# A change to a kernel

A Trainium2 kernel in raw Bass. Each change is traced through the code before it is run; then its result is given, and at the end why.

## The inputs

From the reference program:

~~~python
kernel_name = 'mk_seq_preln_d1_jaxref_r4_e393f2'
~~~

The reference program's inputs, by name, type and shape:

~~~text
L0_attn_x: float32 [32, 512, 256]
L0_attn_W_dq: float32 [64, 256]
L0_attn_W_uq: float32 [256, 64]
L0_attn_W_dkv: float32 [64, 256]
L0_attn_W_uk: float32 [256, 64]
L0_attn_W_uv: float32 [256, 64]
L0_attn_W_o: float32 [256, 256]
L0_ffn_weight: float32 [256, 256]
L0_ffn_aux_weight1: float32 [256, 256]
L0_ffn_aux_weight2: float32 [256, 256]
L0_ffn_bias: float32 [256]
~~~

## The kernel

This version passes the check below. Parts that the changes do not touch are left out, as marked.

~~~python
from contextlib import ExitStack
import concourse.bass as bass
from concourse import mybir
F32 = mybir.dt.float32
BF16 = mybir.dt.bfloat16
ALU = mybir.AluOpType
ACT = mybir.ActivationFunctionType
P = 128
NH, HS = 16, 16
HQ = 4
# ... lines 11 to 28 stand in the diff
def block_kernel(nc, x, w_down, w_uq, w_uqT, w_uk, w_dq, w_uv, w_oT, w_1T, w_a1, w_a2, bias, out):
    NB, T, C = x.shape
    NT = T // P
    CT = C // P
    L = w_uk.shape[1]
    SCALE = float(HS) ** -0.5
    assert (NT, CT, L) == (4, 2, 64)
    def known(k):
        return isinstance(k, int)
    def fills(k):
        return [f[2] for f in FILLS if not (f[2][0] == "A" and known(k) and k == NB - 1)
                and not (f[2][0] == "D" and known(k) and k == 0)]
    def fill_no(k, name):
        if known(k) and k == -1:
            return A_FILLS.index(name)
        base = len(A_FILLS)
        if known(k) and k == 0:
            return base + fills(0).index(name)
        base += len(fills(0))
# ... lines 48 to 53 stand in the diff
    def wait_apart(eng, sem, value, passed):
        eng.wait_ge(sem, value)
        if not known(value):
            eng.sem_inc(passed, 1)
    with ExitStack() as ctx:
        def sb(name, shape, dt=F32):
            return ctx.enter_context(nc.sbuf_tensor(name, shape, dt))
        def pb(name, shape, dt=F32):
            return ctx.enter_context(nc.psum_tensor(name, shape, dt))
        def sem(name):
            return ctx.enter_context(nc.semaphore(name))
        wd = sb("wd", [P, CT, P])
        wuq = sb("wuq", [P, CT, L])
        wuk = sb("wuk", [P, CT, L])
        wdq = sb("wdq", [L, C])
        wuv = sb("wuv", [P, CT, L])
        woT = sb("woT", [P, CT, C])
        w1T = sb("w1T", [P, CT, C])
        wa1 = sb("wa1", [P, CT, C])
        wa2 = sb("wa2", [P, CT, C])
        gqk = sb("gqk", [L, L])
        m1T = sb("m1T", [P, CT, C])
        wf = sb("wf", [P, CT, C])
        wq = sb("wq", [P, C])
        wk = sb("wk", [P, C])
        wv = sb("wv", [P, C])
        bias_b = sb("bias_b", [P, 2, C])
        ident = sb("ident", [P, P])
# ... lines 82 to 87 stand in the diff
        stats = sb("stats", [P, NT, 6])
        mv = sb("mv", [P, NT, 2])
        ve = sb("ve", [P, NT])
        rstd = sb("rstd", [P, NT])
        shift = sb("shift", [P, NT])
        nshift = sb("nshift", [P, NT])
# ... lines 94 to 109 stand in the diff
        yb = sb("yb", [P, NT, C])
        x1 = sb("x1", [P, NT, C])
        stats2 = sb("stats2", [P, NT, 6])
        mv2 = sb("mv2", [P, NT, 2])
        ve2 = sb("ve2", [P, NT])
        rstd2 = sb("rstd2", [P, NT])
        shift2 = sb("shift2", [P, NT])
        nshift2 = sb("nshift2", [P, NT])
# ... lines 118 to 124 stand in the diff
        pv_ps = pb("pv_ps", [P, T])
# ... lines 126 to 135 stand in the diff
        r_in = sem("r_in")
        stat1, mv1 = sem("stat1"), sem("mv1")
        pool1 = sem("pool1")
        xn_ok = sem("xn_ok")
# ... lines 140 to 145 stand in the diff
        s_full = sem("s_full")
        s_read = sem("s_read")
        neg = sem("neg")
        max_in = [sem(f"max_in{i}") for i in range(2)]
        st_full = sem("st_full")
        exp_ok = sem("exp_ok")
        pv_ok = sem("pv_ok")
        yT_ok = sem("yT_ok")
        rden_ok = sem("rden_ok")
        x1_ok = sem("x1_ok")
        stat2, mv2_ok = sem("stat2"), sem("mv2_ok")
        pool2 = sem("pool2")
        xn2_ok = sem("xn2_ok")
# ... lines 159 to 165 stand in the diff
            step(-1, 3, 1)
            for s in range(4):
                step(0, s, 0)
            with eng.Fori(0, (NB - 4) // 2) as i:
                for odd in range(2):
                    for s in range(4):
                        step(i * 2 + 1 + odd, s, 1 - odd)
            for k in range(NB - 3, NB):
                for s in range(4):
                    step(k, s, k % 2)
            step(NB, 0, 0)
            tail()
        def has(k, s):
            if not known(k):
                return True, True, True
            n = 4 * k + s
            return 0 <= n - 1 < NQ * NB, 0 <= n < NQ * NB, 0 <= n + 1 < NQ * NB
        def has_pv(k, s):
            return not known(k) or 0 <= 4 * k + s - 2 < NQ * NB
        def has_batch(b):
            return not known(b) or 0 <= b < NB
        def jobs(k):
            if not known(k):
                return True, True
            return 0 <= k < NB - 1, 1 <= k < NB
        def step_fills(k, s, u):
# ... lines 192 to 197 stand in the diff
                wait(sp, xn_ok, b)
                sp.dma_start(xin[:], x[b].rearrange("(t p) c -> p t c", p=P)).then_inc(x_in, 16)
            def load_res(b):
                sp.dma_start(xres[:], x[b].rearrange("(t p) c -> p t c", p=P)).then_inc(r_in, 16)
            def stack_parts(b, par, which):
                stack, order = ((qs, Q_PART), (ks, K_PART))[which]
                if which == 0:
# ... lines 205 to 215 stand in the diff
                sp.dma_start(out[b, 2 * f * P:2 * (f + 1) * P, :].rearrange("(t p) c -> p t c", p=P),
# ... lines 217 to 230 stand in the diff
            def step(k, s, par):
                _, mt, _ = has(k, s)
                a, d = jobs(k)
                if s == 0 and mt:
                    if has_batch(k + 2):
                        load_x(k + 2)
                    if d:
                        load_res(k - 1)
                if s == 1 and a:
                    stack_parts(k + 1, 1 - par, 0)
                if mt:
                    max_rows(k, s, par)
                if s == 1 and a:
                    stack_parts(k + 1, 1 - par, 1)
# ... lines 245 to 247 left out
            def tail():
                load_res(NB - 1)
                store(NB - 1, 0)
                store(NB - 1, 1)
                for f in range(2):
                    sp.wait_ge(xo_out[f], 16 + 16 * NB)
            programme(sp, prelude, step, tail)
        @block.gpsimd
        def _(pool):
            passed = pool_passed
# ... lines 258 to 286 stand in the diff
                nc.gpsimd.tensor_scalar(ve_[:], mean_var[:, :, 1], 1.0, EPS, ALU.mult, ALU.add)\
                    .then_inc(chain, 1)
                pool.wait_ge(chain, b * 4 + 1)
                nc.gpsimd.tensor_tensor(rstd_[:], ve_[:], half[:], ALU.pow).then_inc(chain, 1)
                pool.wait_ge(chain, b * 4 + 2)
                nc.gpsimd.tensor_tensor(shift_[:], mean_var[:, :, 0], rstd_[:], ALU.mult).then_inc(chain, 1)
                wait_apart(pool, chain, b * 4 + 3, passed)
                nc.gpsimd.tensor_scalar(nshift_[:], shift_[:], -1.0, 1.0, ALU.mult, ALU.mult)\
                    .then_inc(chain, 1)
                wait_apart(pool, chain, b * 4 + 4, passed)
                for t in range(NT):
                    last = nc.gpsimd.tensor_scalar(into[:, t, :], src[:, t, :], rstd_[:, t:t + 1],
                                                   nshift_[:, t:t + 1], ALU.mult, ALU.add)
                last.then_inc(ok, 1)
            def norm1(b):
                norm(b, xin, xn, mv, mv1, pool1, xn_ok, (ve, rstd, shift, nshift))
            def norm2(b):
                norm(b, x1, xn2, mv2, mv2_ok, pool2, xn2_ok, (ve2, rstd2, shift2, nshift2))
# ... lines 305 to 326 stand in the diff
                pool.wait_ge(emptied, fill_no(k, f"D y{t}") + 1)
                if t == 0:
                    pool.wait_ge(r_in, b * 16 + 16)
                nc.gpsimd.tensor_tensor(x1[:, t, :], yb[:, t, :], xres[:, t, :], ALU.add)\
                    .then_inc(x1_ok, 1)
# ... lines 332 to 338 stand in the diff
                a, d = jobs(k)
                n = k * 4 + s
# ... lines 341 to 353 stand in the diff
                        add_ffn(k - 1, 1)
            def tail():
                for t in range(NT):
                    add_residual(NB, t)
                norm2(NB - 1)
                add_ffn(NB - 1, 0)
                add_ffn(NB - 1, 1)
# ... lines 361 to 390 stand in the diff
                pair = (n - 1) * PAIRS + u
                act.wait_ge(st_full, pair + 1)
                wait(act, pv_ok, (n - 2) * 3 + (1, 1, 2, 2, 3)[u])
                nc.scalar.activation(probs[u][:], st_ps[:, (s + 1 + u) % 2, :, :], ACT.Exp, scale=SCALE)\
                    .then_inc(exp_ok, 1)
            def outputs(k, s, n):
                act.wait_ge(pv_ok, (n - 2) * 3 + 3)
                if s == 2 and jobs(k)[1]:
                    act.wait_ge(filled, fill_no(k, "D y3") + 1)
# ... lines 400 to 448 stand in the diff
        @block.vector
        def _(dve):
            passed = dve_passed
            def prep(i, dst, src):
                dve.wait_ge(prep_mm, i + 1)
                nc.vector.tensor_copy(dst, src).then_inc(prep_out, 1)
            def statistics(src, tiles, st_, done):
                for t in tiles:
                    last = nc.vector.bn_stats(st_[:, t, :], src[:, t, :])
                if tiles[-1] == NT - 1:
                    last.then_inc(done, 1)
            def aggregate(b, st_, done, mean_var, ok):
                wait_apart(dve, done, b + 1, passed)
                for t in range(NT):
                    last = nc.vector.bn_aggr(mean_var[:, t, :], st_[:, t, :])
                last.then_inc(ok, 1)
            def stats1(b):
# ... lines 466 to 487 stand in the diff
                nc.vector.tensor_tensor(yb[:, t, :].rearrange("p (h d) -> p h d", h=NH), y[:, :, 0:HS],
                                        rden[:, t % 2, :].unsqueeze(2).to_broadcast([P, NH, HS]), ALU.mult)\
                    .then_inc(emptied, 1)
            def stats2_(b, tiles):
                dve.wait_ge(x1_ok, b * NT + (tiles[-1] + 1))
# ... lines 493 to 539 stand in the diff
            programme(dve, prelude, step, tail)
        @block.tensor
        def _(pe):
            mm = nc.tensor.matmul
            def prelude():
                pe.wait_ge(w_in, 16 * N_W)
                pe.wait_ge(consts, 1)
                for c in range(CT):
                    last = mm(st_ps[0:L, 0, 0, 0:L], wuq[:, c, :], wuk[:, c, :], start=c == 0, stop=c == CT - 1)
                last.then_inc(prep_mm, 1)
                pe.wait_ge(prep_out, 1)
                mm(st_ps[L:P, 0, 1, 0:C], gqk[:], wdq[:], start=True, stop=True).then_inc(prep_mm, 1)
# ... lines 552 to 562 stand in the diff
                        last = mm(s_ps[:, 0, C * m:C * (m + 1)], m1T[:, c, P * m:P * (m + 1)], wa2[:, c, :],
# ... lines 564 to 611 stand in the diff
                q, sp_, pair = (s - 1) % NQ, (1 - par if s == 0 else par), (k * 4 + (s - 1)) * PAIRS + u
                if u == 0:
                    pe.wait_ge(max_in[(s - 1) % 2], k * 32 + (16 * (s // 2 + 1) if s % 2 else 16 * (s // 2)))
                wait(pe, exp_ok, pair - 1)
                for bank in range(2):
                    to = st_ps[:, (s + 1 + u) % 2, bank, :]
                    at_diagonal, masks = {0: (to[:, 0:P], 1), 1: (to[:, 0:2 * P], 2), 2: (
                        to.rearrange("p (x y) -> p x y", x=2)[:, :, 0:P], 2)}[u // 2]
                    mm(at_diagonal, ident_b[:], after[:, 0:masks, :], start=True, stop=False,
                       skip_group_check=True)
# ... lines 622 to 639 stand in the diff
                u = {0: 1, 1: 3, 2: 4}[tiles[0]]
                pe.wait_ge(exp_ok, n * PAIRS + (u + 1))
                if tiles[0] == 0:
                    wait(pe, yT_ok, n)
                for j in tiles:
                    for hh in range(HQ):
                        u, bank, at = next((u, b_, a_) for u in range(PAIRS) for b_, a_, h_, j_ in pair_parts(u)
                                           if (h_, j_) == (hh, j))
                        last = mm(pv_ps[32 * hh:32 * (hh + 1), P * j:T], vv[vp][:, j, HQ * q + hh, :],
                                  probs[u][:, bank, at:at + T - P * j], start=j == 0, stop=j == 2,
                                  skip_group_check=True)
                last.then_inc(pv_ok, 1)
            def step(k, s, par):
                st, _, ss = has(k, s)
                for u in range(PAIRS):
                    if st:
# ... lines 656 to 671 stand in the diff
                for name in D_FILLS:
                    fill(NB, name, 0)
            programme(pe, prelude, step, tail)
def pair_parts(u):
    if u < 2:
        return [(b, 0, 2 * u + b, 0) for b in range(2)]
    if u < 4:
# ... lines 679 to 690 stand in the diff
    import concourse.bacc as bacc
    from concourse.bass_utils import run_bass_kernel_spmd
    x, w_dq, w_uq, w_dkv, w_uk, w_uv, w_o, w1, a1, a2, bias = (np.asarray(a) for a in (
        L0_attn_x, L0_attn_W_dq, L0_attn_W_uq, L0_attn_W_dkv, L0_attn_W_uk, L0_attn_W_uv, L0_attn_W_o,
        L0_ffn_weight, L0_ffn_aux_weight1, L0_ffn_aux_weight2, L0_ffn_bias))
    lat, c = w_dq.shape
    def spread(w):
        return np.ascontiguousarray(w.reshape(lat, 8, 2, HS).transpose(0, 2, 3, 1).reshape(lat, c))
    arrays = {
        "x": x, "w_down": np.concatenate([w_dq, w_dkv]).T, "w_uq": w_uq, "w_uqT": spread(w_uq.T), "w_uk": w_uk,
        "w_dq": spread(w_dq), "w_uv": w_uv, "w_oT": w_o.T, "w_1T": w1.T, "w_a1": a1, "w_a2": a2, "bias": bias,
# ... lines 702 to 704 left out
    args = [nc.dram_tensor(name, a.shape, mybir.dt.from_np(a.dtype), kind="ExternalInput").ap()
            for name, a in arrays.items()]
    out = nc.dram_tensor("out", x.shape, F32, kind="ExternalOutput").ap()
# ... lines 708 to 710 left out
~~~

## The check

Each version is built for the chip and then run in the instruction-level simulator with its race detector on. The run must end, and the outputs must be finite and agree with the reference within bounds. A version can fail by a data race, a semaphore race, a deadlock, NaN or inf, wrong values, a read of memory that it has not written, or a refusal by the build. The simulator fills memory that was never written with NaN and refuses most reads of bytes that still belong to an earlier tile.

## Change 1, to the kernel above

~~~diff
--- before.py
+++ after.py
@@ -11,18 +11,23 @@
 NQ = NH // HQ
 PARTS = 6
 ROWS = PARTS * HS
+K_ST = ROWS + 3
 Q_PART = (0, 0, 1, 1, 0, 2)
 K_PART = (0, 1, 0, 1, 2, 0)
 PAIRS = 5
-UNITS = 10
+UNITS = 9
+HALF = P // 2
 EPS = 1e-5
 MASKED = -3.0e38
 FILLS = (
-    (0, 0, "A xT0"), (0, 1, "A xT1"), (0, 2, "M 0"), (0, 3, "A down"), (0, 4, "A qk0"),
-    (1, 0, "A qk1"), (1, 1, "A qk2"), (1, 2, "A qk3"), (1, 2, "M 1"), (1, 3, "D y0"), (1, 4, "D y1"),
-    (2, 0, "D y2"), (2, 1, "D y3"), (2, 2, "M 2"), (2, 3, "A v0"), (2, 4, "A v1"),
-    (3, 1, "D xT0"), (3, 2, "D xT1"), (3, 2, "M 3"), (3, 3, "D f0"), (3, 4, "D f1"),
+    (0, 0, "A xT0"), (0, 1, "A xT1"), (0, 2, "A down"), (0, 3, "M 0"), (0, 3, "A qk0"), (0, 4, "A qk1"),
+    (1, 0, "A qk2"), (1, 1, "A qk3"), (1, 2, "A v0"), (1, 3, "M 1"), (1, 3, "D y0"), (1, 4, "D y1"),
+    (2, 0, "D y2"), (2, 1, "D y3"), (2, 2, "M 2"), (2, 3, "A v1"),
+    (3, 1, "D xT0"), (3, 2, "D xT1"), (3, 3, "M 3"), (3, 3, "D f0"), (3, 4, "D f1"),
 )
+SPLIT_SLOTS = [(0, 4), (1, 0), (1, 1), (1, 2)]
+MID_SLOTS = [(1, 0), (1, 1), (1, 2), (1, 3)]
+LOW_SLOTS = [(1, 0), (1, 1), (1, 2), (1, 3)]
 Y_SLOTS = [f[:2] for f in FILLS if f[2][:3] == "D y"]
 A_FILLS = [f[2] for f in FILLS if f[2][0] == "A"]
 D_FILLS = [f[2] for f in FILLS if f[2][0] == "D"]
@@ -48,6 +53,9 @@
         if known(k) and k == NB:
             return base + len(FILLS) * (NB - 2) + len(fills(NB - 1)) + D_FILLS.index(name)
         return (k - 1) * len(FILLS) + base + fills(k).index(name)
+    def second_bank(k, name):
+        return (known(k) and (k == -1 and A_FILLS.index(name) % 2 == 1
+                              or k == NB and D_FILLS.index(name) % 2 == 1))
     def wait(eng, sem, value):
         if not known(value) or value > 0:
             eng.wait_ge(sem, value)
@@ -82,6 +90,7 @@
         ident_b = sb("ident_b", [P, P], BF16)
         causal = sb("causal", [P, T])
         after = sb("after", [P, 2, P], BF16)
+        ones = sb("ones", [ROWS, NH * T * 3 // ROWS], BF16)
         half = sb("half", [P, NT])
         xin = sb("xin", [P, NT, C])
         xres = sb("xres", [P, NT, C])
@@ -94,16 +103,19 @@
         xn = sb("xn", [P, NT, C])
         xnT = sb("xnT", [P, CT, T])
         downT = sb("downT", [P, T])
-        part = [[sb(f"{n}part{i}", [P, 2, T], BF16) for i in range(3)] for n in "qk"]
+        qk = [sb(f"qk{j}", [P, T]) for j in range(4)]
+        qpart = [sb(f"qpart{i}", [P, T // HALF, 2, HALF], BF16) for i in range(3)]
+        kpart = [sb(f"kpart{i}", [P, 2, T], BF16) for i in range(3)]
         rest = [[sb(f"{n}rest{g}", [P, T]) for g in range(2)] for n in "qk"]
-        qs = [sb(f"qs{i}", [P, NH, T], BF16) for i in range(2)]
+        qs = [sb(f"qs{i}", [P, NH // 2, T // HALF, 2, HALF], BF16) for i in range(2)]
         ks = [sb(f"ks{i}", [P, NH, T], BF16) for i in range(2)]
         vv = [sb(f"vv{i}", [P, NT, NH, 32]) for i in range(2)]
-        mx = sb("mx", [P, NQ, NT, HQ])
-        scrap = sb("scrap", [P, 2, T])
-        nm = sb("nm", [P, 2, NT, 3, HQ], BF16)
-        nr = sb("nr", [P, 2, 2, NT, HQ])
-        nmT = sb("nmT", [3 * HQ, 2, T], BF16)
+        NM = HQ // 2 * (T // HALF)
+        mx = sb("mx", [P, NQ, NM])
+        scrap = sb("scrap", [P, 2, T], BF16)
+        nm = sb("nm", [P, 2, 3, NM], BF16)
+        nr = sb("nr", [P, 2, 2, NM])
+        nmT = sb("nmT", [3 * NM, 2, P], BF16)
         probs = [sb(f"probs{u}", [P, 2, T]) for u in range(PAIRS)]
         yT = sb("yT", [P, NQ, T])
         rden = sb("rden", [P, 2, NH])
@@ -118,7 +130,6 @@
         xn2 = sb("xn2", [P, NT, C])
         xn2T = sb("xn2T", [P, CT, T])
         hb = sb("hb", [P, 2, 2, C])
-        th = sb("th", [P, 2, 2, C])
         xo = sb("xo", [P, 2, 2, C])
         st_ps = pb("st_ps", [P, 2, 2, T])
         s_ps = pb("s_ps", [P, 2, T])
@@ -126,10 +137,14 @@
         sh_ps = pb("sh_ps", [P, T])
         sh_bf = sh_ps[:].bitcast(BF16)
         w_in = sem("w_in")
+        f_in = sem("f_in")
         dve_passed = sem("dve_passed")
         pool_passed = sem("pool_passed")
+        pe_passed = sem("pe_passed")
         consts = sem("consts")
         tri0 = sem("tri0")
+        padded = sem("padded")
+        ones_in = sem("ones_in")
         prep_mm = sem("prep_mm")
         prep_out = sem("prep_out")
         x_in = sem("x_in")
@@ -140,6 +155,7 @@
         filled = sem("filled")
         emptied = sem("emptied")
         hi_ok = sem("hi_ok")
+        rest_ok = sem("rest_ok")
         mid_ok = sem("mid_ok")
         low_ok = sem("low_ok")
         stacked = sem("stacked")
@@ -159,7 +175,7 @@
         th_ok = sem("th_ok")
         xo_ok = sem("xo_ok")
         xo_out = [sem(f"xo_out{i}") for i in range(2)]
-        N_W = 12
+        N_W, N_F = 7, 5
         block = ctx.enter_context(nc.Block())
         def programme(eng, prelude, step, tail):
             prelude()
@@ -192,6 +208,12 @@
             if known(k) and k in (-1, NB):
                 return []
             return [f[2] for f in FILLS if f[:2] == (s, u) and f[2] in fills(k)]
+        def bank(k, name):
+            return pv_ps if second_bank(k, name) else sh_ps
+        def part(which, i, g):
+            return (qpart[i][:, :, g, :], kpart[i][:, g, :])[which]
+        def as_part(which, v):
+            return (v.rearrange("p (j q) -> p j q", q=HALF), v)[which]
         @block.sync
         def _(sp):
             def load_x(b):
@@ -205,11 +227,11 @@
                     wait(sp, st_full, (b - 1) * (PAIRS * NQ))
                 for r, p in sorted(enumerate(order), key=lambda a: a[1]):
                     sp.wait_ge((hi_ok, mid_ok, low_ok)[p], b * 4 + 2 * (which + 1))
-                    sp.dma_start(stack[par][HS * r:HS * (r + 1), :, :], part[which][p][:])\
+                    sp.dma_start(stack[par][HS * r:HS * (r + 1)], (qpart, kpart)[which][p][:])\
                         .then_inc(stacked, 16)
             def max_rows(k, s, par):
                 sp.wait_ge(emptied, fill_no(k, f"M {s}") + 1)
-                sp.dma_start(qs[par][ROWS:ROWS + 3, HQ * s:HQ * (s + 1), :], nmT[:, s % 2, :])\
+                sp.dma_start(qs[par][ROWS:ROWS + 3, 2 * s:2 * (s + 1)], nmT[:, s % 2, :])\
                     .then_inc(max_in[s % 2], 16)
             def store(b, f):
                 sp.wait_ge(xo_ok, b * 2 + (f + 1))
@@ -217,14 +239,18 @@
                              xo[:, f]).then_inc(xo_out[f], 16)
             def prelude():
                 load_x(0)
-                for dst, src in ((wd, w_down), (wuq, w_uq), (wuk, w_uk), (wuv, w_uv), (woT, w_oT),
-                                 (w1T, w_1T), (wa1, w_a1), (wa2, w_a2)):
+                for dst, src in ((wuq, w_uq), (wuk, w_uk), (wuv, w_uv), (woT, w_oT), (wd, w_down)):
                     sp.dma_start(dst[:], src.rearrange("(t p) n -> p t n", p=P)).then_inc(w_in, 16)
                 sp.dma_start(wdq[:], w_dq).then_inc(w_in, 16)
-                for t in range(2):
-                    sp.dma_start(bias_b[:, t, :], bias.partition_broadcast(P)).then_inc(w_in, 16)
                 sp.wait_ge(consts, 1)
                 sp.dma_start(wq[0:L, :], w_uqT).then_inc(w_in, 16)
+                for dst, src in ((w1T, w_1T), (wa1, w_a1), (wa2, w_a2)):
+                    sp.dma_start(dst[:], src.rearrange("(t p) n -> p t n", p=P)).then_inc(f_in, 16)
+                for t in range(2):
+                    sp.dma_start(bias_b[:, t, :], bias.partition_broadcast(P)).then_inc(f_in, 16)
+                sp.wait_ge(padded, 1)
+                for i in range(2):
+                    sp.dma_start(ks[i][ROWS:K_ST], ones[:]).then_inc(ones_in, 16)
                 load_x(1)
                 stack_parts(0, 0, 0)
                 stack_parts(0, 0, 1)
@@ -258,29 +284,24 @@
             def prelude():
                 for t in (wk, wv, wq, ident, ident_b, causal, after):
                     nc.gpsimd.memset(t[:], 0.0)
-                for i in range(2):
-                    for t in (qs[i], ks[i], vv[i]):
-                        nc.gpsimd.memset(t[:], 0.0)
                 nc.gpsimd.memset(half[:], -0.5).then_inc(tri0, 1)
                 pool.wait_ge(tri0, 1)
-                for i in range(2):
-                    nc.gpsimd.memset(ks[i][ROWS:ROWS + 3, :, :], 1.0).then_inc(tri0, 1)
-                    pool.wait_ge(tri0, i + 2)
-                for i in range(2):
-                    nc.gpsimd.memset(vv[i][:, :, :, HS:HS + 1], 1.0)
                 for t in (ident, ident_b):
                     nc.gpsimd.affine_select(out=t[:], in_=t[:], compare_op=ALU.not_equal, fill=1.0, base=0,
                                             pattern=[[-1, P]], channel_multiplier=1)
                 nc.gpsimd.affine_select(out=after[:], in_=after[:], compare_op=ALU.is_ge, fill=MASKED, base=0,
-                                        pattern=[[0, 2], [1, P]], channel_multiplier=-1)
-                tri = causal[:, T - P:T]
-                nc.gpsimd.affine_select(out=tri, in_=tri, compare_op=ALU.is_ge, fill=MASKED, base=0,
-                                        pattern=[[-1, P]], channel_multiplier=1).then_inc(consts, 1)
+                                        pattern=[[0, 2], [1, P]], channel_multiplier=-1).then_inc(tri0, 1)
+                for a in range(2):
+                    tri = causal[HALF * a:HALF * (a + 1), T - HALF:T]
+                    pool.wait_ge(tri0, 2 + a)
+                    nc.gpsimd.affine_select(out=tri, in_=tri, compare_op=ALU.is_ge, fill=MASKED, base=0,
+                                            pattern=[[-1, HALF]], channel_multiplier=1)\
+                        .then_inc((tri0, consts)[a], 1)
+                pool.wait_ge(consts, 1)
+                norm1(0)
                 for f in range(2):
                     pool.sem_inc(xo_out[f], 16)
-                norm1(0)
-                for j in range(4):
-                    low(0, j)
+                norm1(1)
             def norm(b, src, into, mean_var, done, chain, ok, tmp):
                 ve_, rstd_, shift_, nshift_ = tmp
                 wait_apart(pool, done, b + 1, passed)
@@ -305,22 +326,22 @@
             def low(b, j):
                 which, g = j // 2, j % 2
                 pool.wait_ge(mid_ok, b * 4 + (j + 1))
-                nc.gpsimd.tensor_tensor(part[which][2][:, g, :], rest[which][g][:], part[which][1][:, g, :],
+                nc.gpsimd.tensor_tensor(part(which, 2, g), as_part(which, rest[which][g][:]), part(which, 1, g),
                                         ALU.subtract).then_inc(low_ok, 1)
             def negate(n, s):
                 i = s % 2
-                m = mx[:, s, :, :]
+                m = mx[:, s, :]
                 wait_apart(pool, s_read, n * UNITS + UNITS, passed)
-                nc.gpsimd.tensor_scalar(nm[:, i, :, 0, :], m, -1.0, 1.0, ALU.mult, ALU.mult).then_inc(neg, 1)
+                nc.gpsimd.tensor_scalar(nm[:, i, 0], m, -1.0, 1.0, ALU.mult, ALU.mult).then_inc(neg, 1)
                 pool.wait_ge(neg, n * 5 + 1)
-                nc.gpsimd.tensor_tensor(nr[:, i, 0], m, nm[:, i, :, 0, :], ALU.add).then_inc(neg, 1)
+                nc.gpsimd.tensor_tensor(nr[:, i, 0], m, nm[:, i, 0], ALU.add).then_inc(neg, 1)
                 wait_apart(pool, neg, n * 5 + 2, passed)
-                nc.gpsimd.tensor_scalar(nm[:, i, :, 1, :], nr[:, i, 0], -1.0, 1.0, ALU.mult, ALU.mult)\
+                nc.gpsimd.tensor_scalar(nm[:, i, 1], nr[:, i, 0], -1.0, 1.0, ALU.mult, ALU.mult)\
                     .then_inc(neg, 1)
                 pool.wait_ge(neg, n * 5 + 3)
-                nc.gpsimd.tensor_tensor(nr[:, i, 1], nr[:, i, 0], nm[:, i, :, 1, :], ALU.add).then_inc(neg, 1)
+                nc.gpsimd.tensor_tensor(nr[:, i, 1], nr[:, i, 0], nm[:, i, 1], ALU.add).then_inc(neg, 1)
                 wait_apart(pool, neg, n * 5 + 4, passed)
-                nc.gpsimd.tensor_scalar(nm[:, i, :, 2, :], nr[:, i, 1], -1.0, 1.0, ALU.mult, ALU.mult)\
+                nc.gpsimd.tensor_scalar(nm[:, i, 2], nr[:, i, 1], -1.0, 1.0, ALU.mult, ALU.mult)\
                     .then_inc(neg, 1)
             def add_residual(k, t):
                 b = k - 1
@@ -332,7 +353,7 @@
             def add_ffn(b, f):
                 pool.wait_ge(th_ok, b * 2 + (f + 1))
                 pool.wait_ge(xo_out[f], b * 16 + 16)
-                nc.gpsimd.tensor_tensor(xo[:, f], x1[:, 2 * f:2 * f + 2, :], th[:, f], ALU.add)\
+                nc.gpsimd.tensor_tensor(xo[:, f], x1[:, 2 * f:2 * f + 2, :], hb[:, f], ALU.add)\
                     .then_inc(xo_ok, 1)
             def step(k, s, par):
                 st, mt, _ = has(k, s)
@@ -341,13 +362,13 @@
                 for u in range(PAIRS):
                     if u == 0 and mt:
                         negate(n, s)
-                    if a and s == 1 and u < 4:
-                        low(k + 1, u)
+                    if a and (s, u) in LOW_SLOTS:
+                        low(k + 1, LOW_SLOTS.index((s, u)))
                     if d and (s, u) in Y_SLOTS:
                         add_residual(k, Y_SLOTS.index((s, u)))
-                    if d and (s, u) == (2, 4):
+                    if d and (s, u) == (2, 2):
                         norm2(k - 1)
-                    if (s, u) == (3, 3) and has_batch(k + 2):
+                    if st and (s, u) == (3, 3) and has_batch(k + 2):
                         norm1(k + 2)
                     if d and (s, u) == (3, 4):
                         add_ffn(k - 1, 0)
@@ -361,30 +382,27 @@
             programme(pool, prelude, step, tail)
         @block.scalar
         def _(act):
-            def copy_out(k, name, dst, src):
+            def copy_out(k, name, dst, view=lambda whole: whole):
                 act.wait_ge(filled, fill_no(k, name) + 1)
-                nc.scalar.activation(dst, src, ACT.Copy).then_inc(emptied, 1)
-            def hi(k, j):
-                which, g = j // 2, j % 2
-                act.wait_ge(filled, fill_no(k, f"A qk{j}") + 1)
-                if j == 0:
-                    wait(act, stacked, (k + 1) * (16 * 2 * PARTS))
-                nc.scalar.activation(part[which][0][:, g, :], sh_ps[:], ACT.Copy).then_inc(hi_ok, 1)
+                nc.scalar.activation(dst, view(bank(k, name)[:]), ACT.Copy).then_inc(emptied, 1)
             def mid(k, j):
                 which, g = j // 2, j % 2
-                act.wait_ge(emptied, fill_no(k, f"A qk{j}") + 1)
-                nc.scalar.activation(part[which][1][:, g, :], rest[which][g][:], ACT.Copy).then_inc(mid_ok, 1)
+                act.wait_ge(rest_ok, k * 4 + (4 + j + 1))
+                nc.scalar.activation(part(which, 1, g), as_part(which, rest[which][g][:]), ACT.Copy)\
+                    .then_inc(mid_ok, 1)
             def values(k, f, par):
                 copy_out(k, f"A v{f}", vv[par][:, 2 * f:2 * f + 2, :, 0:HS],
-                         sh_ps[:].rearrange("p (t h d) -> p t h d", t=2, h=NH))
+                         lambda whole: whole.rearrange("p (t h d) -> p t h d", t=2, h=NH))
             def prelude():
-                copy_out(-1, "A xT0", xnT[:, 0, :], sh_ps[:])
-                copy_out(-1, "A xT1", xnT[:, 1, :], sh_ps[:])
-                copy_out(-1, "A down", downT[:], sh_ps[:])
+                copy_out(-1, "A xT0", xnT[:, 0, :])
+                copy_out(-1, "A xT1", xnT[:, 1, :])
+                copy_out(-1, "A down", downT[:])
                 for j in range(4):
-                    hi(-1, j)
-                    mid(-1, j)
-                act.wait_ge(consts, 1)
+                    copy_out(-1, f"A qk{j}", qk[j][:])
+                    if j > 0:
+                        mid(-1, j - 1)
+                mid(-1, 3)
+                act.wait_ge(padded, 1)
                 values(-1, 0, 0)
                 values(-1, 1, 0)
             def exp(n, s, u):
@@ -400,49 +418,41 @@
                 nc.scalar.activation(yT[:, (s - 2) % NQ, :], pv_ps[:], ACT.Copy).then_inc(yT_ok, 1)
             def tanh(k, f):
                 act.wait_ge(emptied, fill_no(k, f"D f{f}") + 1)
-                nc.scalar.activation(th[:, f], hb[:, f], ACT.Tanh).then_inc(th_ok, 1)
+                nc.scalar.activation(hb[:, f], hb[:, f], ACT.Tanh).then_inc(th_ok, 1)
+            def evacuate(k, name, s, par):
+                i = int(name[-1]) if name[-1].isdigit() else 0
+                if name[:3] == "A x":
+                    copy_out(k, name, xnT[:, i, :])
+                elif name == "A down":
+                    copy_out(k, name, downT[:])
+                elif name[:3] == "A q":
+                    copy_out(k, name, qk[i][:])
+                elif name[:3] == "A v":
+                    values(k, i, 1 - par)
+                elif name[0] == "M":
+                    copy_out(k, name, nmT[:, s % 2, :], lambda whole: sh_bf[0:3 * NM, 0:P])
+                elif name[:3] == "D x":
+                    copy_out(k, name, xn2T[:, i, :])
             def step(k, s, par):
-                st, mt, _ = has(k, s)
+                st, _, _ = has(k, s)
                 a, d = jobs(k)
                 n = k * 4 + s
                 for u in range(PAIRS):
                     if st:
                         exp(n, s, u)
-                    if u == 2 and has_pv(k, s):
+                    if u == 1 and has_pv(k, s):
                         outputs(k, s, n)
-                    if u == 2 and a and s == 1:
-                        mid(k, 2)
-                        hi(k, 3)
-                    if u == 2 and d and s == 3:
-                        copy_out(k, "D xT1", xn2T[:, 1, :], sh_ps[:])
-                    if u == 2 and mt:
-                        act.wait_ge(filled, fill_no(k, f"M {s}") + 1)
-                        nc.scalar.activation(nmT[:, s % 2, :], sh_bf[0:3 * HQ, 0:T], ACT.Copy)\
-                            .then_inc(emptied, 1)
-                    if a and (s, u) == (0, 0):
-                        copy_out(k, "A xT0", xnT[:, 0, :], sh_ps[:])
-                    if a and (s, u) == (0, 1):
-                        copy_out(k, "A xT1", xnT[:, 1, :], sh_ps[:])
-                    if a and (s, u) == (0, 3):
-                        copy_out(k, "A down", downT[:], sh_ps[:])
-                    if a and (s, u) == (0, 4):
-                        hi(k, 0)
-                    if a and s == 1 and u < 2:
-                        mid(k, u)
-                        hi(k, u + 1)
-                    if a and (s, u) == (1, 3):
-                        mid(k, 3)
-                    if a and s == 2 and u >= 3:
-                        values(k, u - 3, 1 - par)
-                    if d and (s, u) == (3, 1):
-                        copy_out(k, "D xT0", xn2T[:, 0, :], sh_ps[:])
+                    for name in step_fills(k, s, u):
+                        evacuate(k, name, s, par)
+                    if a and (s, u) in MID_SLOTS:
+                        mid(k, MID_SLOTS.index((s, u)))
                     if d and (s, u) == (3, 4):
                         tanh(k, 0)
                         tanh(k, 1)
             def tail():
                 outputs(NB, 1, 4 * NB + 1)
-                copy_out(NB, "D xT0", xn2T[:, 0, :], sh_ps[:])
-                copy_out(NB, "D xT1", xn2T[:, 1, :], sh_ps[:])
+                copy_out(NB, "D xT0", xn2T[:, 0, :])
+                copy_out(NB, "D xT1", xn2T[:, 1, :])
                 tanh(NB, 0)
                 tanh(NB, 1)
             programme(act, prelude, step, tail)
@@ -466,22 +476,32 @@
                 dve.wait_ge(x_in, b * 16 + 16)
                 wait(dve, xn_ok, b)
                 statistics(xin, range(NT), stats, stat1)
-            def left(k, j):
+            def split(k, j):
                 which, g = j // 2, j % 2
+                dve.wait_ge(emptied, fill_no(k, f"A qk{j}") + 1)
+                if j == 0:
+                    wait(dve, stacked, (k + 1) * (16 * 2 * PARTS))
+                nc.vector.tensor_copy(part(which, 0, g), as_part(which, qk[j][:])).then_inc(hi_ok, 1)
                 dve.wait_ge(hi_ok, k * 4 + (4 + j + 1))
-                nc.vector.tensor_tensor(rest[which][g][:], sh_ps[:], part[which][0][:, g, :], ALU.subtract)\
-                    .then_inc(emptied, 1)
+                nc.vector.tensor_tensor(as_part(which, rest[which][g][:]), as_part(which, qk[j][:]),
+                                        part(which, 0, g), ALU.subtract).then_inc(rest_ok, 1)
+            def low0(j):
+                which, g = j // 2, j % 2
+                dve.wait_ge(mid_ok, j + 1)
+                nc.vector.tensor_tensor(part(which, 2, g), as_part(which, rest[which][g][:]), part(which, 1, g),
+                                        ALU.subtract).then_inc(low_ok, 1)
             def unit(n, s, i):
                 wait_apart(dve, s_full, n * UNITS + (i + 1), passed)
-                for hh, t, at in unit_parts(i):
+                bank = (s + i) % 2
+                for pair, j, at in unit_parts(i):
+                    w = HALF * (j + 1)
                     last = nc.vector.tensor_tensor_reduce(
-                        scrap[:, i % 2, at:at + P * (t + 1)], s_ps[:, i % 2, at:at + P * (t + 1)],
-                        causal[:, T - P * (t + 1):T], 1.0, MASKED, ALU.add, ALU.max,
-                        mx[:, s, t, hh:hh + 1])
+                        scrap[:, bank, at:at + w], s_ps[:, bank, at:at + w], causal[:, T - w:T], 1.0, MASKED,
+                        ALU.add, ALU.max, mx[:, s, T // HALF * pair + j:T // HALF * pair + j + 1])
                 last.then_inc(s_read, 1)
             def normalise(k, t):
                 b = k - 1
-                y = sh_ps[:].rearrange("p (h e) -> p h e", h=NH)
+                y = bank(k, f"D y{t}")[:].rearrange("p (h e) -> p h e", h=NH)
                 dve.wait_ge(filled, fill_no(k, f"D y{t}") + 1)
                 nc.vector.reciprocal(rden[:, t % 2, :], y[:, :, HS]).then_inc(rden_ok, 1)
                 dve.wait_ge(rden_ok, b * NT + (t + 1))
@@ -493,47 +513,58 @@
                 statistics(x1, tiles, stats2, stat2)
             def add_bias(k, f):
                 dve.wait_ge(filled, fill_no(k, f"D f{f}") + 1)
-                nc.vector.tensor_tensor(hb[:, f], sh_ps[:].rearrange("p (t c) -> p t c", t=2), bias_b[:],
-                                        ALU.add).then_inc(emptied, 1)
+                nc.vector.tensor_tensor(hb[:, f], bank(k, f"D f{f}")[:].rearrange("p (t c) -> p t c", t=2),
+                                        bias_b[:], ALU.add).then_inc(emptied, 1)
             def prelude():
+                for i in range(2):
+                    nc.vector.memset(vv[i][:, :, :, HS:HS + 1], 1.0)
+                    nc.vector.memset(vv[i][:, :, :, HS + 1:], 0.0)
+                nc.vector.memset(ones[:], 1.0).then_inc(padded, 1)
+                stats1(0)
+                aggregate(0, stats, stat1, mv, mv1)
                 dve.wait_ge(consts, 1)
                 prep(0, gqk[:], st_ps[0:L, 0, 0, 0:L])
                 prep(1, wk[L:P, :], st_ps[L:P, 0, 1, 0:C])
                 prep(2, wv[L:P, :], st_ps[L:P, 1, 0, 0:C])
                 prep(3, m1T[:], st_ps[:, 1, 1, :].rearrange("p (t c) -> p t c", t=CT))
+                for j in range(4):
+                    split(-1, j)
+                    if j > 0:
+                        low0(j - 1)
+                low0(3)
                 prep(4, wf[:], s_ps[:, 0, :].rearrange("p (t c) -> p t c", t=CT))
-                stats1(0)
-                aggregate(0, stats, stat1, mv, mv1)
-                for j in range(4):
-                    left(-1, j)
+                stats1(1)
+                aggregate(1, stats, stat1, mv, mv1)
             def step(k, s, par):
                 _, _, ss = has(k, s)
                 a, d = jobs(k)
                 for u in range(PAIRS):
                     if ss:
-                        for i in (2 * u, 2 * u + 1):
+                        for i in range(2 * u, min(2 * u + 2, UNITS)):
                             unit(k * 4 + (s + 1), (s + 1) % NQ, i)
-                    if a and (s, u) == (0, 4):
-                        left(k, 0)
-                    if a and s == 1 and u < 3:
-                        left(k, u + 1)
-                    if d and (s, u) in Y_SLOTS:
-                        normalise(k, Y_SLOTS.index((s, u)))
+                    if a and (s, u) in SPLIT_SLOTS:
+                        split(k, SPLIT_SLOTS.index((s, u)))
+                    for name in step_fills(k, s, u):
+                        i = int(name[-1]) if name[-1].isdigit() else 0
+                        if name[:3] == "D y":
+                            normalise(k, i)
+                        elif name[:3] == "D f":
+                            add_bias(k, i)
+                    if d and (s, u) == (2, 1):
+                        stats2_(k - 1, [0, 1])
                     if d and (s, u) == (2, 2):
-                        stats2_(k - 1, [0, 1])
-                    if d and (s, u) == (2, 3):
                         stats2_(k - 1, [2, 3])
                         aggregate(k - 1, stats2, stat2, mv2, mv2_ok)
-                    if (s, u) == (3, 1) and has_batch(k + 2):
+                    if has(k, s)[0] and (s, u) == (3, 1) and has_batch(k + 2):
                         stats1(k + 2)
-                    if (s, u) == (3, 2) and has_batch(k + 2):
+                    if has(k, s)[0] and (s, u) == (3, 2) and has_batch(k + 2):
                         aggregate(k + 2, stats, stat1, mv, mv1)
-                    if d and s == 3 and u >= 3:
-                        add_bias(k, u - 3)
             def tail():
                 for t in range(NT):
                     normalise(NB, t)
-                stats2_(NB - 1, range(NT))
+                    if t == 2:
+                        stats2_(NB - 1, [0, 1])
+                stats2_(NB - 1, [2, 3])
                 aggregate(NB - 1, stats2, stat2, mv2, mv2_ok)
                 add_bias(NB, 0)
                 add_bias(NB, 1)
@@ -552,11 +583,17 @@
                 for c in range(CT):
                     last = mm(st_ps[L:P, 1, 0, 0:C], wuv[:, c, :], woT[:, c, :], start=c == 0, stop=c == CT - 1)
                 last.then_inc(prep_mm, 1)
+                pe.wait_ge(prep_out, 3)
+                for name in A_FILLS[:3]:
+                    fill(-1, name, 0)
+                pe.wait_ge(f_in, 16 * N_F)
                 for m in range(CT):
                     for c in range(CT):
                         last = mm(st_ps[:, 1, 1, C * m:C * (m + 1)], wa1[:, c, P * m:P * (m + 1)], w1T[:, c, :],
                                   start=c == 0, stop=c == CT - 1)
                 last.then_inc(prep_mm, 1)
+                for name in A_FILLS[3:]:
+                    fill(-1, name, 0)
                 pe.wait_ge(prep_out, 4)
                 for m in range(CT):
                     for c in range(CT):
@@ -564,48 +601,50 @@
                                   start=c == 0, stop=c == CT - 1)
                 last.then_inc(prep_mm, 1)
                 pe.wait_ge(prep_out, 5)
-                for name in A_FILLS:
-                    fill(-1, name, 0)
+                pe.wait_ge(ones_in, 32)
             def fill(k, name, s):
-                wait(pe, emptied, fill_no(k, name))
-                kind, i = name[:-1], int(name[-1]) if name[-1].isdigit() else 0
+                no = fill_no(k, name)
+                if known(k) and k in (-1, NB) and name not in ("A down", "A qk0", "D f0"):
+                    no -= 1
+                wait(pe, emptied, no)
+                to = bank(k, name)
+                i = int(name[-1]) if name[-1].isdigit() else 0
                 if name[:3] == "A x":
                     if i == 0:
                         pe.wait_ge(xn_ok, k + 2)
                     for t in range(NT):
-                        last = nc.tensor.transpose(sh_ps[:, P * t:P * (t + 1)], xn[:, t, P * i:P * (i + 1)],
+                        last = nc.tensor.transpose(to[:, P * t:P * (t + 1)], xn[:, t, P * i:P * (i + 1)],
                                                    ident[:])
                 elif name == "A down":
                     for c in range(CT):
-                        last = mm(sh_ps[:], wd[:, c, :], xnT[:, c, :], start=c == 0, stop=c == CT - 1)
+                        last = mm(to[:], wd[:, c, :], xnT[:, c, :], start=c == 0, stop=c == CT - 1)
                 elif name[:3] == "A q":
                     w, g = (wq, wk)[i // 2], i % 2
-                    last = mm(sh_ps[:], w[:, P * g:P * (g + 1)], downT[:], start=True, stop=True)
+                    last = mm(to[:], w[:, P * g:P * (g + 1)], downT[:], start=True, stop=True)
                 elif name[:3] == "A v":
                     for t in range(2):
                         at = P * (2 * i + t)
-                        last = mm(sh_ps[:, C * t:C * (t + 1)], downT[:, at:at + P], wv[:], start=True, stop=True)
+                        last = mm(to[:, C * t:C * (t + 1)], downT[:, at:at + P], wv[:], start=True, stop=True)
                 elif name[:1] == "M":
-                    pe.wait_ge(neg, (k * 4 + s) * 5 + 5)
-                    for t in range(NT):
-                        last = nc.tensor.transpose(sh_bf[0:3 * HQ, P * t:P * (t + 1)],
-                                                   nm[:, s % 2, t, :, :].rearrange("p i h -> p (i h)"), ident_b[:])
+                    wait_apart(pe, neg, (k * 4 + s) * 5 + 5, pe_passed)
+                    last = nc.tensor.transpose(sh_bf[0:3 * NM, 0:P],
+                                               nm[:, s % 2].rearrange("p i m -> p (i m)"), ident_b[:])
                 elif name[:3] == "D y":
                     pe.wait_ge(yT_ok, k * 4)
                     for q in range(NQ):
-                        last = nc.tensor.transpose(sh_ps[:, P * q:P * (q + 1)], yT[:, q, P * i:P * (i + 1)],
+                        last = nc.tensor.transpose(to[:, P * q:P * (q + 1)], yT[:, q, P * i:P * (i + 1)],
                                                    ident[:])
                 elif name[:3] == "D x":
                     if i == 0:
                         pe.wait_ge(xn2_ok, k)
                     for t in range(NT):
-                        last = nc.tensor.transpose(sh_ps[:, P * t:P * (t + 1)], xn2[:, t, P * i:P * (i + 1)],
+                        last = nc.tensor.transpose(to[:, P * t:P * (t + 1)], xn2[:, t, P * i:P * (i + 1)],
                                                    ident[:])
                 else:
                     for t in range(2):
                         at = P * (2 * i + t)
                         for c in range(CT):
-                            last = mm(sh_ps[:, C * t:C * (t + 1)], xn2T[:, c, at:at + P], wf[:, c, :],
+                            last = mm(to[:, C * t:C * (t + 1)], xn2T[:, c, at:at + P], wf[:, c, :],
                                       start=c == 0, stop=c == CT - 1)
                 last.then_inc(filled, 1)
             def transposed_scores(k, s, u, par):
@@ -622,18 +661,21 @@
                     for b_, at, hh, j in pair_parts(u):
                         if b_ == bank:
                             h = HQ * q + hh
-                            last = mm(to[:, at:at + T - P * j], ks[sp_][:, h, P * j:P * (j + 1)],
-                                      qs[sp_][:, h, P * j:T], start=False, stop=True, skip_group_check=True)
+                            last = mm(to[:, at:at + T - P * j].rearrange("p (x y) -> p x y", y=HALF),
+                                      ks[sp_][0:K_ST, h, P * j:P * (j + 1)], qs[sp_][0:K_ST, h // 2, 2 * j:, h % 2, :],
+                                      start=False, stop=True, skip_group_check=True)
                 last.then_inc(st_full, 1)
             def scores(k, s, i, par):
                 q, sp_, n = (s + 1) % NQ, (1 - par if s == NQ - 1 else par), k * 4 + (s + 1)
                 if q == 0 and i == 0:
                     pe.wait_ge(stacked, (k + 2) * (16 * 2 * PARTS))
                 wait(pe, s_read, n * UNITS + (i - 1))
-                for hh, t, at in unit_parts(i):
-                    h = HQ * q + hh
-                    last = mm(s_ps[:, i % 2, at:at + P * (t + 1)], qs[sp_][0:ROWS, h, P * t:P * (t + 1)],
-                              ks[sp_][0:ROWS, h, 0:P * (t + 1)], start=True, stop=True)
+                for pair, j, at in unit_parts(i):
+                    w = HALF * (j + 1)
+                    for a in range(2):
+                        last = mm(s_ps[HALF * a:HALF * (a + 1), (q + i) % 2, at:at + w],
+                                  qs[sp_][0:ROWS, HQ // 2 * q + pair, j, a, :],
+                                  ks[sp_][0:ROWS, HQ * q + 2 * pair + a, 0:w], start=True, stop=True)
                 last.then_inc(s_full, 1)
             def outputs(k, s, lag, tiles, par):
                 q, vp, n = (s - lag) % NQ, (1 - par if s < lag else par), k * 4 + (s - lag)
@@ -656,16 +698,20 @@
                         transposed_scores(k, s, u, par)
                     if ss:
                         scores(k, s, 2 * u, par)
+                    for name in step_fills(k, s, u):
+                        if name[0] == "M":
+                            fill(k, name, s)
                     if u == 0 and has_pv(k, s):
                         outputs(k, s, 2, [1, 3], par)
                     if u == 1 and has_pv(k, s):
                         outputs(k, s, 2, [2], par)
                     if u == 3 and st:
                         outputs(k, s, 1, [0], par)
-                    if ss:
+                    if ss and 2 * u + 1 < UNITS:
                         scores(k, s, 2 * u + 1, par)
                     for name in step_fills(k, s, u):
-                        fill(k, name, s)
+                        if name[0] != "M":
+                            fill(k, name, s)
             def tail():
                 outputs(NB, 1, 2, [1, 3], 0)
                 outputs(NB, 1, 2, [2], 0)
@@ -679,12 +725,10 @@
         return [(b, at, 2 * (u - 2) + b, j) for b in range(2) for at, j in ((0, 3), (P, 1))]
     return [(b, 2 * P * i, 2 * b + i, 2) for b in range(2) for i in range(2)]
 def unit_parts(i):
-    a, i = 2 * (i // 5), i % 5
-    if i < 2:
-        return [(a + i, 3, 0)]
-    if i < 4:
-        return [(a + i - 2, 2, 0), (a + i - 2, 0, 3 * P)]
-    return [(a, 1, 0), (a + 1, 1, 2 * P)]
+    if i == 8:
+        return [(0, 3, 0), (1, 3, 4 * HALF)]
+    pair, i = divmod(i, 4)
+    return [(pair, 7 - i, 0)] + ([(pair, i - 1, (8 - i) * HALF)] if i else [])
 def kernel(L0_attn_x, L0_attn_W_dq, L0_attn_W_uq, L0_attn_W_dkv, L0_attn_W_uk, L0_attn_W_uv, L0_attn_W_o,
            L0_ffn_weight, L0_ffn_aux_weight1, L0_ffn_aux_weight2, L0_ffn_bias):
     import numpy as np
~~~

### Trace

1. Hunks in order, no judgement.
   - Constants: K_ST = 99, UNITS = 9, HALF = 64, reordered FILLS, slot lists.
   - `second_bank`: the `-1` and `NB` fills alternate `sh_ps`/`pv_ps`.
   - Buffers: `ones`, `qk`, `qpart`/`kpart`, five-dimensional `qs`, smaller `mx`/`scrap`/`nm`/`nmT`; `th` goes.
   - Semaphores: `f_in`, `pe_passed`, `padded`, `ones_in`, `rest_ok`; N_W, N_F = 7, 5.
   - SP: new DMA shapes and weight order.
   - Pool: the `qs`/`ks`/`vv` memsets go; two triangles; `norm1(1)` moves into the prelude; `add_ffn` reads `hb`.
   - ACT: evacuation driven by `step_fills`, in-place tanh.
   - DVE: `split`, `low0`, nine units, memsets.
   - PE: prelude fills interleaved, `no -= 1`, M fills earlier, 64-row score matmuls.
   - `unit_parts` is rewritten.

2. Space. Per partition in bytes: weights through `after` 24576; `ones` and `half` 25104; `xin`, `xres`, small statistics, `xn`, `xnT`, `downT` 43728; `qk` 51920; parts 64208; `rest` 72400; `qs` and `ks` 137936; `vv` 154320; `mx` to `nmT` 157584; `probs` 178064; `yT`, `rden`, `yb`, `x1` 194576; second statistics 194768; `xn2`, `xn2T`, `hb`, `xo` 211152. The Trainium skill's SBUF page leaves about 208 KiB, 212992. The old total is about 210032. It fits, with less than 2 KiB spare. PSUM stays 4+2+1+1 banks.

3. Units. i=0: j=7, 512 columns. i=1: 448+64. i=2: 384+128. i=3: 320+192. i=4..7 repeat for pair 1; i=8: j=3 twice, 256+256. Every (pair, j) appears once and every row fits a bank. The bank is `(q + i) % 2` on PE and `(s + i) % 2` on DVE with the same q; 9n+i has parity n+i, so banks alternate across n. `wait(pe, s_read, n * UNITS + (i - 1))` means unit g-2 has been read. At the boundary, n=1, i=0 waits for 8 reads, so unit 7 is gone, the previous user of bank 1. `negate` waits 9n+9. The counts agree.

4. Are layouts consistent? `spread` puts partition d*8+hp in group g. `qpart` [128, 8, 2, 64] flattens to row d, then (hp, j, g, q), which is `qs` with head 2*hp+g. K gives (hp, g, T), head order again. `nmT` has 48×128 = 6144 elements; row i*16+pair*8+j, column a*64+q, against `qs[ROWS:ROWS+3, 2s:2s+2]` as (pair, j, a, q). `ones` is 96×256 = 24576 = 3×16×512. All match.

5. With the memsets removed, does anyone read unwritten bytes? Scores read rows 0:96, transposed scores `0:K_ST`. `ks` rows 96–98 come from `ones`, which DVE fills before `padded`; PE holds `ones_in` at 32, the sum of both DMAs. `qs` rows 96–98 come from `max_rows`, gated by `max_in`. `vv` column 16 and columns 17 up are DVE memsets, columns 0:16 ACT after `padded`. Nothing outside these is touched.

6. Prelude fills. Order xT0, xT1, down, qk0..qk3, v0, v1; odd ones use `pv_ps`. Waits on `emptied`: none, none, 2, 3, 3, 4, 5, 6, 7. Each same-bank predecessor (two back) is emptied, and `A down`, `A qk0` wait in full for `xnT`, `downT`. All nine emptyings are ACT's, in order. Step 0's `A xT0` waits 9, before any PV write to `pv_ps`.

7. Tail fills. Does `D y0` at NB overwrite `sh_ps` while DVE still reads `D f1` of NB-1, since it waits one less? Its other wait, `yT_ok` at 4*NB, comes from an ACT copy queued after `tanh(NB-1, 1)`, and that waited on `emptied` for that very `D f1`. The read is therefore finished. y1 writes `pv_ps` only after the same `yT_ok`. y2 waits y0, y3 waits y1, xT0 also waits `xn2_ok`, which needs all four residuals; f0 waits in full; f1's predecessor xT1 is included.

8. Prelude deadlock. PE waits `prep_out` 3, fills three, waits `f_in` 80, runs the m1T product, then fills qk. DVE's `prep(3)` precedes `split`, and PE asks for `prep_out` 4 only after the fills; v1 needs ACT's qk copies, whose `mid` calls need DVE splits after `prep(3)`. SP reaches `load_x(1)` after every weight and `ones` DMA; it needs `norm1(0)`, fed by DVE before `consts`. `norm1(1)` needs `aggregate(1)`, last in the DVE prelude. There is no cycle.

9. `norm1(1)` overwrites `xn`; is batch 0 already transposed? `aggregate(1)` follows `split(-1, 0)`, which waits for qk0's evacuation, after both xT fills. Ordered.

10. Splits in a middle step k. `split(k,0)` waits `emptied` for qk0 and `stacked` (k+1)*192, all twelve DMAs of batch k; 2×6×16 = 192. That covers reuse of hi, mid, low and `rest`. `hi_ok` and `rest_ok` targets are 4k+5+j. `qk[j]` is rewritten a batch later, after ACT's `mid` waited on `rest_ok`. `low_ok` is raised by DVE in the prelude and Pool afterwards; Pool's first waits `mid_ok` 5, which follows DVE's fourth.

11. `A v0` now at (1, 2): does ACT overwrite `vv[1-par]` still in use by batch k-1? Its last PV reads are issued at (1,0) and (1,1). The PE page says matmuls complete in program order, so `filled` for v0 follows them.

12. Without `th`, can `add_bias` overwrite `hb` before `add_ffn` reads it? The next `D f0` needs `xn2_ok` from a `norm2` placed after both `add_ffn` calls on Pool's queue. `bias_b` lacks a DVE wait on `f_in`, but `filled` passes through PE's `f_in` wait.

13. Steady waits. ACT at (2,1) waits `filled` for y3. PE fills y3 at (2,1) needing y2's emptying by DVE at (2,0); PE's matmuls before it need earlier exps. M fills precede other fills of a slot in the list too, so `fill_no` matches issue order. M 1 needs v0 emptied at (1,2) and `neg` from u=0.

14. Legality and values. Score outputs start at partitions 0 and 64, M=64, in different quadrants, so `start=True` does not clear the other half. `scrap` in bf16 receives discarded data; the maxima stay fp32 in `mx`, and any row shift cancels in softmax. The triangles chain tri0 2, 3, then `consts`.

15. Forecast: a pass. The riskiest access is `D y0` into `sh_ps` in the tail, closed by `act.wait_ge(emptied, fill_no(k, f"D f{f}") + 1)` ahead of the last `yT_ok`. Residual risk lies in the tight SBUF space and builder checks on the bf16 `scrap`.

Verdict before the run: it passes the check (chance of passing: 80 in 100).

### Result

The version passed the check.

## Why change 1 passed

A near version failed with a data race:

~~~text
RaceCondition: Serialization hazard (Pool instruction with Q7 core 0 reading SBUF partitions 64-79 then Pool instruction with Q7 core 4 reading SBUF partitions 64-79): the earlier instruction is Pool instruction #18 and engine Pool is only synchronized with Pool instructions through #17 when the current instruction issues; two Q7 cores both reading, or both writing, the same 16 SBUF partitions at the same time can corrupt data and hang the Pool engine (seen on trn2 hardware). Make the Pool engine wait for the earlier instruction's completion before it issues the current one.
Earlier instruction:
[cut]
~~~

From that version to this one:

~~~diff
--- before.py
+++ after.py
@@ -298,4 +298,5 @@
                                             pattern=[[-1, HALF]], channel_multiplier=1)\
                         .then_inc((tri0, consts)[a], 1)
+                pool.wait_ge(consts, 1)
                 norm1(0)
                 for f in range(2):
@@ -583,4 +584,5 @@
                     last = mm(st_ps[L:P, 1, 0, 0:C], wuv[:, c, :], woT[:, c, :], start=c == 0, stop=c == CT - 1)
                 last.then_inc(prep_mm, 1)
+                pe.wait_ge(prep_out, 3)
                 for name in A_FILLS[:3]:
                     fill(-1, name, 0)
~~~

The place most easily broken is the Pool prelude. The new triangle is built in two halves, and for `a = 1` the operand `causal[HALF * a:HALF * (a + 1), T - HALF:T]` starts at partition 64. Counted from there, core 0 takes partitions 64-79. `norm1(0)` follows, with operands from partition 0, so core 4 takes 64-79.

The near version lacked `pool.wait_ge(consts, 1)` between them. Its message (core 0, then core 4, both reading 64-79) fits the second half triangle and, likely, norm's first `tensor_scalar`. The rule, stated by the message, is that two cores must not read the same 16 partitions at once. The second triangle increments `consts`, so the wait closes it.

Norm's own wait on `mv1` does not help: DVE now runs `aggregate(0, ...)` before `dve.wait_ge(consts, 1)`. The older kernel was safe because its triangle covered all 128 partitions from 0, and DVE's statistics came after its `consts` wait.

The other restored line, `pe.wait_ge(prep_out, 3)`, holds `A qk2` and `A qk3` behind DVE's copy into `wk[L:P, :]`; `prep_out` 4 is awaited only after those fills. `A v0` does not need it for `wv[L:P, :]`: it waits for qk2's emptying, which ACT does after `mid(-1, 0)`, and that waits for a DVE split placed after `prep(2)`. That separate gap follows from the code; the near run stopped on the Pool pair, so it is not run.

On a chip. No chip run of this version is shown, and a pass in the simulator leaves that open.

The trace in hindsight. The forecast was right, but no step closes the risk that the near version hit. Step 14 says "The triangles chain tri0 2, 3, then `consts`", which is true, yet it does not ask what follows the second triangle on Pool. Step 8 lists `prep_out` 3 only in a deadlock check, not as the guard of `wk`. Step 15 names the tail's `D y0`, which is closed as described, as riskiest.

One number is false, in step 2: "The old total is about 210032". Undoing the listed growth (`qk` 8192, `ones` 512) and restoring `th` 4096, `scrap` 2048 and `nmT` 1536 gives 210128. The new total, 211152, recounts. Step 1 is also wrong to call `mx` and `nm` smaller: they keep 256 and 192 bytes per partition in a new order, and only `scrap` and `nmT` shrink.

The result settles step 15's doubts about space and the bf16 `scrap` for the check.

To carry over. When a change splits a Pool operation so that an operand starts at a partition other than 0, check that Pool waits for it before its next instruction with another start partition, and whether moved work elsewhere used to supply that order.
